# A change to a kernel

A Trainium2 kernel in Tile for eight cores. Each change is traced through the code before it is run; then its result is given, and at the end why.

## The inputs

From the reference program:

~~~python
kernel_name = 'mk_decoder_postln_d1_seqx_r4_4fc5f6'
~~~

The reference program's inputs, by name, type and shape, before any split over the cores:

~~~text
x: bfloat16 [2, 512, 1024]
ctx_4096: bfloat16 [2, 1024, 1024]
L0_attn_wq: bfloat16 [4096, 1024]
L0_attn_wk: bfloat16 [1024, 1024]
L0_attn_wv: bfloat16 [1024, 1024]
L0_attn_wo: bfloat16 [1024, 4096]
L0_xattn_x1_scale: bfloat16 [1]
L0_xattn_x1_zp: bfloat16 [1]
L0_xattn_x2_scale: bfloat16 [1]
L0_xattn_x2_zp: bfloat16 [1]
L0_ffn_w_gate: bfloat16 [2752, 1024]
L0_ffn_w_up: bfloat16 [2752, 1024]
L0_ffn_w_down: bfloat16 [1024, 2752]
~~~

## The kernel

This version passes the check below.

~~~python
import concourse.bass as bass
from concourse import mybir
from concourse.masks import make_identity
BF = mybir.dt.bfloat16
F32 = mybir.dt.float32
I16 = mybir.dt.int16
U8 = mybir.dt.uint8
ALU = mybir.AluOpType
ACTF = mybir.ActivationFunctionType
AX = mybir.AxisListType
ENG = mybir.EngineType
G8 = [list(range(8))]
ORDER = """
warm kA0 vA0 kA0e:a vA0e:a kA1 q00 kA1e:a q01 q00e:a q03 q01e:a sc q02 q03e:a u0s q02e:a u1s u0m q11 u1m u0x
kB q11e:v u1x u0n u2s kBe:v u0t u2m u3s u0y:a q13 u3m u2x q10 u1n q13e:a u2n u1t q10e:a u0p u1y:v u3x u4s vA1
u0o:v u4m u2t vA1e:a vB u2y:a u3n u4x u2p fq0:v u3t u2o:v u1p vBe:a u5s u4n u1o:a q12 u3y:a fq2:v fq5:a fq2b
u5m u3p q12e:a u4t u3o:a u7s u4y:a w013 u7m u5x w012 w011 w013e:v u7x u5n u6s w003 w011e:v w012e:a u6m u5t
w003e:a u4p u5y:a w010 u7n u6x w001 w010e:v fq5b u7t rs001 u4o:a fq0b u7y:a w002 u6n w001e:a u5p fq3:v w002e:a
u6t u5o:a fq7:v w000 u6y:a fq7b u7p fq6:v w000e:a u6p u7o:a fq6b rs000 u6o:a fq3b fq1:a w103 fq4:v w100
w103e:a fq4b fq1b w112 w100e:a w102 m0a w112e:a w113 w102e:a m0b w113e:a w101 m0c rs011 w110 w101e:a m0d m0e
w111 w110e:a w111e:a m0f m0g:a rs010 m0h m0i m1a m0j m0k m1b m1c m0l m0m m1d m0n m0o m1e m0p:a ag0 m1f m1g:a
m1h m1i g02 m1j g02s p02 m1k m1l m1m m1n m1o p02t g00 m1p:a p02g ag1 p02c p00 g00s g01 p00t p00g p00c g11 g01s
p01 g11s p11 p01t p01g p01c g12 p11t p11g p11c d001 g12s p12 d001e:a d003 p12t d002 p12g d003e:v p12c d000
d002e:a g10 d000e:a rs100 p10 g10s d013 p10t d012 p10g d013e:v p10c d011 d012e:a d010 d011e:a d112 d010e:a
d111 rs101 d112e:a d110 d111e:a d113 d110e:a d102 d113e:a d101 d102e:a d100 d101e:a f0a d103 d100e:v f0b rs110
d103e:a rs111 f0c f0d f0e f0f f1a f0g f1b f2a f1c f2b o0 f1d f2c f1e f2d f1f f2e f1g f2f f2g o1 o2
""".split()
ALL = ("core_a", "core_b", "hbm")
def input_shard_spec():
    return {
        "ctx_4096": ("core_a", None, None),
        "L0_attn_wq": (ALL, None),
        "L0_attn_wk": (ALL, None),
        "L0_attn_wv": (ALL, None),
        "L0_attn_wo": (None, ALL),
        "L0_ffn_w_gate": (ALL, None),
        "L0_ffn_w_up": (ALL, None),
        "L0_ffn_w_down": (None, ALL),
    }
def kernel(tc, ins, outs):
    nc = tc.nc
    x, ctx, out = ins["x"], ins["ctx_4096"], outs[0]
    wq, wk, wv, wo = (ins["L0_attn_" + n] for n in ("wq", "wk", "wv", "wo"))
    wg, wu, wd = (ins["L0_ffn_w_" + n] for n in ("gate", "up", "down"))
    sb = tc.sbuf_pool(name="sb", bufs=1)
    wk2 = tc.sbuf_pool(name="wk2", bufs=2)
    psS = tc.psum_pool(name="psS", bufs=2)
    psM = tc.psum_pool(name="psM", bufs=3)
    psT = tc.psum_pool(name="psT", bufs=1)
    man = tc.manual_schedule(engines={ENG.PE, ENG.DVE, ENG.Activation, ENG.SP, ENG.Pool})
    with sb as sb, wk2 as wp, psS as psS, psM as psM, psT as psT, man:
        xT = [sb.tile([128, 8, 512], BF, name=f"xT{h}", tag=f"xT{h}") for h in range(2)]
        wqT = sb.tile([128, 8, 512], BF, name="wqT")
        wkT = sb.tile([128, 8, 128], BF, name="wkT")
        wvT = sb.tile([128, 8, 128], BF, name="wvT")
        woT = sb.tile([128, 4, 1024], BF, name="woT")
        wgT = sb.tile([128, 8, 384], BF, name="wgT")
        wuT = sb.tile([128, 8, 384], BF, name="wuT")
        wdT = sb.tile([128, 3, 1024], BF, name="wdT")
        KT = sb.tile([128, 2, 512], BF, name="KT")
        V = sb.tile([128, 2, 4, 128], BF, name="V")
        cr = sb.tile([128, 8, 1024], BF, name="cr", tag="big0")
        cq = sb.tile([128, 8, 1024], BF, name="cq", tag="big1")
        xo = [sb.tile([128, 512], BF, name=f"xo{h}") for h in range(2)]
        QT = [sb.tile([128, 4, 512], BF, name=f"QT{h}") for h in range(2)]
        OT = [sb.tile([128, 4, 512], BF, name=f"OT{h}") for h in range(2)]
        red = [[sb.tile([128, 512], BF, name=f"red{i}{h}") for h in range(2)] for i in range(2)]
        part = [sb.tile([128, 4, 1024], BF, name=f"part{h}") for h in range(2)]
        x2f = [sb.tile([128, 512], F32, name=f"x2f{h}") for h in range(2)]
        allx = [None, None]
        ident = sb.tile([128, 128], BF, name="ident")
        make_identity(nc, ident[:])
        mask = sb.tile([128, 256], F32, name="mask")
        nc.gpsimd.memset(mask[:], 0.0)
        nc.gpsimd.affine_select(out=mask[:], in_=mask[:], compare_op=ALU.is_ge, fill=1e30,
                                base=128, pattern=[[-1, 256]], channel_multiplier=1)
        nc.gpsimd.affine_select(out=mask[:], in_=mask[:], compare_op=ALU.is_ge, fill=1e30,
                                base=-1, pattern=[[1, 256]], channel_multiplier=-1)
        mhalf = sb.tile([128, 1], F32, name="mhalf")
        nc.gpsimd.memset(mhalf[:], -0.5)
        ones1 = sb.tile([1, 128], F32, name="ones1")
        nc.gpsimd.memset(ones1[:], 1.0)
        eps1 = sb.tile([1, 2], F32, name="eps1")
        nc.gpsimd.memset(eps1[:], 0.0)
        nc.gpsimd.memset(eps1[:, 1:2], 1e-5)
        fold = [sb.tile([128, 128], F32, name=f"fold{h}") for h in range(2)]
        for h in range(2):
            nc.gpsimd.memset(fold[h][:], 0.0)
        for base in (0, 64, -64):
            nc.gpsimd.affine_select(out=fold[0][:], in_=fold[0][:], compare_op=ALU.not_equal, fill=0.5,
                                    base=base, pattern=[[-1, 128]], channel_multiplier=1)
        for q in range(2):
            blk = fold[1][q * 64:(q + 1) * 64, q * 64:(q + 1) * 64]
            for base in (0, 32, -32):
                nc.gpsimd.affine_select(out=blk, in_=blk, compare_op=ALU.not_equal, fill=0.5,
                                        base=base, pattern=[[-1, 64]], channel_multiplier=1)
        perm = sb.tile([128, 2, 16, 2, 2], BF, name="perm")
        nc.gpsimd.memset(perm[:], 0.0)
        for c in range(2):
            nc.gpsimd.affine_select(out=perm[:, c], in_=perm[:, c], compare_op=ALU.not_equal, fill=1.0,
                                    base=-32 * c, pattern=[[-2, 16], [-64, 2], [-1, 2]], channel_multiplier=1)
        mvB = sb.tile([128, 2], F32, name="mvB")
        nc.gpsimd.memset(mvB[:], 0.0)
        def tx(dst, src, eng=None):
            (eng or nc.sync).dma_start_transpose(out=dst, in_=src)
        def tx_x(h, b, eng=None):
            tx(xT[h][:, :, b * 256:(b + 1) * 256], x[b, h * 256:(h + 1) * 256, :], eng)
        tx(wkT[:], wk[:, :])
        tx_x(0, 0)
        tx(wvT[:], wv[:, :])
        tx_x(0, 1)
        for g in range(4):
            tx(wqT[:, :, g * 128:(g + 1) * 128], wq[g * 128:(g + 1) * 128, :])
        tx_x(1, 0)
        tx_x(1, 1)
        tx(woT[:], wo[:, :])
        for d, s in ((wgT, wg), (wuT, wu)):
            tx(d[:, :, 0:256], s[0:256, :])
            tx(d[:, :, 256:384], s[216:344, :])
        tx(wdT[:, 0:2, :], wd[:, 0:256])
        tx(wdT[:, 2:3, :], wd[:, 216:344])
        scb = sb.tile([128, 4], BF, name="scb")
        sc = sb.tile([128, 8], F32, name="sc")
        for j, n in enumerate(("x1_scale", "x1_zp", "x2_scale", "x2_zp")):
            nc.gpsimd.dma_start(out=scb[:, j:j + 1], in_=ins["L0_xattn_" + n][:].partition_broadcast(128))
        for k in range(4):
            nc.sync.dma_start(out=cr[:, 2 * k:2 * k + 2, :], in_=ctx[0, k * 256:(k + 1) * 256, :].rearrange("(a p) d -> p a d", p=128))
        pid = nc.sync.partition_id()
        xrows = x.rearrange("b t d -> (b t) d")
        own = [xrows[bass.ds(pid * 64 + (pid // 4) * 256 + h * 256, 64), :] for h in range(2)]
        for c in range(2):
            nc.sync.dma_start(out=xo[0][c * 64:(c + 1) * 64, :], in_=own[0][:, c * 512:(c + 1) * 512])
        for q in range(2):
            for c in range(2):
                nc.sync.dma_start(out=xo[1][q * 64 + c * 32:q * 64 + c * 32 + 32, :],
                                  in_=own[1][:, c * 512:(c + 1) * 512].rearrange("(i s u) d -> s i u d", s=2, u=2)[q])
        nc.gpsimd.memset(wdT[0:40, 2, :], 0.0)
        def mm512():
            return psM.tile([128, 512], F32, name="mm")
        def ev(eng, dst, src, mul=None):
            if eng == "a":
                if mul is None:
                    nc.scalar.copy(out=dst, in_=src)
                else:
                    nc.scalar.mul(out=dst, in_=src, mul=mul)
            elif mul is None:
                nc.vector.tensor_copy(dst, src)
            else:
                nc.vector.tensor_scalar(out=dst, in0=src, scalar1=mul, scalar2=None, op0=ALU.mult)
        ops = {}
        def op(name, fn):
            ops[name] = fn
        R = {}
        def scalars():
            nc.vector.tensor_copy(sc[:, 0:4], scb[:])
            nc.vector.reciprocal(sc[:, 4:5], sc[:, 0:1])
            nc.vector.reciprocal(sc[:, 5:6], sc[:, 2:3])
            nc.vector.tensor_tensor(out=sc[:, 6:7], in0=sc[:, 0:1], in1=sc[:, 2:3], op=ALU.mult)
        op("sc", scalars)
        def fq_x(k, eng):
            v = wp.tile([128, 1024], I16 if eng == "a" else U8, name="fqv", bufs=3)
            R["fq", k] = v, eng
            if eng == "a":
                nc.scalar.activation(out=v[:], in_=cr[:, k, :], func=ACTF.Relu, scale=sc[:, 5:6], bias=sc[:, 3:4])
            else:
                nc.vector.tensor_scalar(out=v[:], in0=cr[:, k, :], scalar1=sc[:, 5:6], scalar2=sc[:, 3:4], op0=ALU.mult, op1=ALU.add)
        def fq_b(k):
            v, eng = R["fq", k]
            if eng == "a":
                nc.vector.tensor_scalar(out=cq[:, k, :], in0=v[:], scalar1=255.0, scalar2=sc[:, 3:4], op0=ALU.min, op1=ALU.subtract)
            else:
                nc.vector.tensor_scalar(out=cq[:, k, :], in0=v[:], scalar1=sc[:, 3:4], scalar2=None, op0=ALU.subtract)
        for k in range(8):
            op(f"fq{k}", lambda eng, k=k: fq_x(k, eng))
            op(f"fq{k}b", lambda k=k: fq_b(k))
        warm = sb.tile([128, 512], BF, name="warm")
        nc.vector.memset(warm[:], 0.0)
        def warmup():
            ps = mm512()
            for i in range(10):
                nc.tensor.matmul(ps[:], warm[:, 0:128], warm[:], start=True, stop=True)
        op("warm", warmup)
        def kproj(n, h, b0, nb):
            o, N = b0 * 256, nb * 256
            ps = R[n] = mm512()
            for k in range(8):
                nc.tensor.matmul(ps[:, 0:N], wkT[:, k, :], xT[h][:, k, o:o + N], start=k == 0, stop=k == 7)
        def kproj_e(n, h, b0, nb, eng):
            ev(eng, KT[:, b0:b0 + nb, h * 256:(h + 1) * 256], R[n][:, 0:nb * 256].rearrange("p (b t) -> p b t", t=256))
        def vproj(n, h, b0, nb):
            ps = R[n] = mm512()
            for j in range(2 * nb):
                o = (b0 * 2 + j) * 128
                for k in range(8):
                    nc.tensor.matmul(ps[:, j * 128:(j + 1) * 128], xT[h][:, k, o:o + 128],
                                     wvT[:, k, :], start=k == 0, stop=k == 7)
        def vproj_e(n, h, b0, nb, eng):
            ev(eng, V[:, b0:b0 + nb, 2 * h:2 * h + 2, :], R[n][:, 0:256 * nb].rearrange("p (b t n) -> p b t n", t=2, n=128))
        for s, h, b0, nb in (("A0", 0, 0, 1), ("A1", 0, 1, 1), ("B", 1, 0, 2)):
            op("k" + s, lambda a=("k" + s, h, b0, nb): kproj(*a))
            op("k" + s + "e", lambda eng, a=("k" + s, h, b0, nb): kproj_e(*a, eng))
            op("v" + s, lambda a=("v" + s, h, b0, nb): vproj(*a))
            op("v" + s + "e", lambda eng, a=("v" + s, h, b0, nb): vproj_e(*a, eng))
        def qproj(h, g):
            ps = R["q", h, g] = mm512()
            for k in range(8):
                nc.tensor.matmul(ps[:], wqT[:, k, g * 128:(g + 1) * 128], xT[h][:, k, :], start=k == 0, stop=k == 7)
        def qproj_e(h, g, eng):
            ev(eng, QT[h][:, g, :], R["q", h, g][:], -128.0 ** -0.5)
        for h in range(2):
            for g in range(4):
                op(f"q{h}{g}", lambda h=h, g=g: qproj(h, g))
                op(f"q{h}{g}e", lambda eng, h=h, g=g: qproj_e(h, g, eng))
        class Unit:
            def __init__(self, h, b, gp):
                self.h, self.b, self.gp = h, b, gp
                self.m0 = [128 if 2 * h + qh == 0 else 0 for qh in range(2)]
            def s1(self):
                h, b, gp = self.h, self.b, self.gp
                S = self.S = psS.tile([128, 4, 256], F32, name="S")
                for qh in range(2):
                    m0, qb = self.m0[qh], 2 * h + qh
                    for g in range(2):
                        nc.tensor.matmul(S[:, 2 * qh + g, m0:256], QT[h][:, 2 * gp + g, b * 256 + qh * 128:b * 256 + qh * 128 + 128],
                                         KT[:, b, qb * 128 - 128 + m0:qb * 128 + 128], start=True, stop=True, skip_group_check=True)
            def max(self):
                nm = self.nm = wp.tile([128, 4], F32, name="nm", bufs=6)
                for g in range(4):
                    v = self.S[:, g, self.m0[g // 2]:256]
                    nc.vector.tensor_tensor_reduce(out=v, in0=v, in1=mask[:, self.m0[g // 2]:256], scale=1.0, scalar=3e38,
                                                   op0=ALU.add, op1=ALU.min, accum_out=nm[:, g:g + 1])
            def exp(self):
                P = self.P = wp.tile([128, 4, 256], BF, name="P")
                sm = self.sm = wp.tile([128, 4], F32, name="sm", bufs=6)
                for g in range(4):
                    m = self.m0[g // 2]
                    nc.scalar.activation(out=P[:, g, m:256], in_=self.S[:, g, m:256], func=ACTF.Exp, bias=self.nm[:, g:g + 1],
                                         scale=-1.0, accum_out=sm[:, g:g + 1])
            def norm(self):
                P = self.P
                rs = wp.tile([128, 4], F32, name="rs", bufs=6)
                nc.vector.reciprocal(rs[:], self.sm[:])
                for g in range(4):
                    m = self.m0[g // 2]
                    nc.vector.tensor_scalar(out=P[:, g, m:256], in0=P[:, g, m:256], scalar1=rs[:, g:g + 1], scalar2=None, op0=ALU.mult)
            def tr(self):
                P, m0 = self.P, self.m0
                PTp = self.PTp = psT.tile([128, 2, 4, 128], BF, name="pt")
                for n in (1, 0):
                    for g in range(4):
                        if n * 128 >= m0[g // 2]:
                            nc.tensor.transpose(PTp[:, n, g, :], P[:, g, n * 128:(n + 1) * 128], ident[:])
            def tr_e(self, eng):
                PT, PTp = wp.tile([128, 2, 4, 128], BF, name="PTs"), self.PTp
                self.PT = PT
                if self.h == 0:
                    ev(eng, PT[:, 1], PTp[:, 1])
                    ev(eng, PT[:, 0, 2:4], PTp[:, 0, 2:4])
                else:
                    ev(eng, PT[:], PTp[:])
            def pv(self):
                h, b, gp = self.h, self.b, self.gp
                po = self.po = mm512()
                for qh in range(2):
                    qb = 2 * h + qh
                    ns = [n for n in range(2) if n * 128 >= self.m0[qh]]
                    for n in ns:
                        nc.tensor.matmul(po[:, qh * 256:(qh + 1) * 256], V[:, b, qb - 1 + n, :],
                                         self.PT[:, n, 2 * qh:2 * qh + 2, :].rearrange("p g q -> p (g q)"),
                                         start=n == ns[0], stop=n == 1)
            def pv_e(self, eng):
                h, b, gp = self.h, self.b, self.gp
                ev(eng, OT[h][:, 2 * gp:2 * gp + 2, b * 256:(b + 1) * 256].rearrange("p g (t q) -> p g t q", t=2),
                   self.po[:].rearrange("p (t g q) -> p g t q", t=2, g=2))
        for i, (h, gp, b) in enumerate((h, gp, b) for h in range(2) for gp in range(2) for b in range(2)):
            u = Unit(h, b, gp)
            for s, f in zip("smxntypo", (u.s1, u.max, u.exp, u.norm, u.tr, u.tr_e, u.pv, u.pv_e)):
                op(f"u{i}{s}", f)
        def tsel(ap, t):
            return ap.rearrange("p (j t) -> p j t", t=4)[:, :, t]
        turn = [0]
        def coll(**kw):
            turn[0] += 1
            return tc.collective(replica_groups=G8, sems=1, stream=f"s{turn[0] % 3}", **kw)
        def rs_piece(i, h, c):
            if h == 0:
                pieces = [(part[h][:, :, c * 512:(c + 1) * 512], red[i][h][c * 64:(c + 1) * 64, :])]
            else:
                pieces = [(part[h][:, 2 * c:2 * c + 2, d * 512:(d + 1) * 512], red[i][h][c * 64 + d * 32:c * 64 + d * 32 + 32, :])
                          for d in range(2)]
            srcs, dsts = [p[0] for p in pieces], [p[1] for p in pieces]
            with coll(shared_outs=dsts, shared_ins=srcs) as cc:
                (s,) = cc.sems
                inc = 0
                for src, dst in pieces:
                    inc += cc.remote_dma_broadcast_einops(dst, src, remote_sem=s, reduce="R (S i) t d -> S (i t) d", op=ALU.add, sizes={"S": 8})
                cc.wait_inc(s, inc, acquire=dsts, acquire_for_writing=srcs)
        def proj(n, h, lhs, rhsT, nk, c, t):
            ps = R[n] = mm512()
            for k in range(nk):
                nc.tensor.matmul(ps[:], tsel(lhs[:, k, :], t), rhsT[:, k, c * 512:(c + 1) * 512], start=k == 0, stop=k == nk - 1)
        def proj_e(n, h, c, t, eng, mul=None):
            ev(eng, part[h][:, t, c * 512:(c + 1) * 512], R[n][:], mul)
        for h in range(2):
            for c in range(2):
                for t in range(4):
                    n = f"w{h}{c}{t}"
                    op(n, lambda n=n, h=h, c=c, t=t: proj(n, h, OT[h], woT, 4, c, t))
                    op(n + "e", lambda eng, n=n, h=h, c=c, t=t: proj_e(n, h, c, t, eng))
                    n = f"d{h}{c}{t}"
                    op(n, lambda n=n, h=h, c=c, t=t: proj(n, h, inter[h], wdT, 3, c, t))
                    op(n + "e", lambda eng, n=n, h=h, c=c, t=t: proj_e(n, h, c, t, eng, 128.0))
                for i in range(2):
                    op(f"rs{i}{h}{c}", lambda i=i, h=h, c=c: rs_piece(i, h, c))
        class LN:
            def __init__(self, h, sub=None):
                self.h, self.sub = h, sub
                self.r = slice(0, 128) if sub is None else slice(sub * 64, sub * 64 + 64)
            def stats(self, y):
                self.y, r = y, self.r
                st = wp.tile([128, 6], F32, name="st", bufs=4)
                nc.vector.bn_stats(st[r], y)
                self.mv = wp.tile([128, 2], F32, name="mv", bufs=4) if self.sub is None else mvB
                nc.vector.bn_aggr(self.mv[r], st[r])
            def fold(self):
                fp, r = mm512(), self.r
                self.fp = fp[r, 0:2]
                kw = {} if self.sub is None else dict(tile_position=(0, self.sub * 64), skip_group_check=True)
                nc.tensor.matmul(self.fp, ones1[:, r], eps1[:], start=True, stop=False, **kw)
                nc.tensor.matmul(self.fp, fold[self.h][:, r], self.mv[:], start=False, stop=True, **kw)
            def var(self):
                mv, fp, r = self.mv, self.fp, self.r
                ms = self.ms = wp.tile([128, 4], F32, name="ms", bufs=4)
                nc.vector.tensor_tensor(out=ms[r, 0:1], in0=mv[r, 0:1], in1=fp[:, 0:1], op=ALU.subtract)
                nc.vector.scalar_tensor_tensor(out=ms[r, 1:2], in0=ms[r, 0:1], scalar=ms[r, 0:1], in1=fp[:, 1:2], op0=ALU.mult, op1=ALU.add)
                nc.vector.tensor_copy(ms[r, 3:4], fp[:, 0:1])
            def pow(self):
                r = self.r
                nc.gpsimd.tensor_tensor(out=self.ms[r, 2:3], in0=self.ms[r, 1:2], in1=mhalf[r], op=ALU.pow)
            def norm(self, dst):
                r = self.r
                nc.vector.tensor_scalar(out=dst, in0=self.y, scalar1=self.ms[r, 3:4], scalar2=self.ms[r, 2:3], op0=ALU.subtract, op1=ALU.mult)
        def gather(dst, src):
            with coll(shared_outs=[dst]) as cc:
                (s,) = cc.sems
                inc = cc.remote_dma_broadcast_einops(dst, src, remote_sem=s, repeat="R p f -> S p R f")
                cc.wait_inc(s, inc, acquire=[dst])
        def transp(src):
            tp = psT.tile([128, 4, 128], BF, name="pt")
            for k in range(4):
                nc.tensor.transpose(tp[:, k, :], src[:, k * 128:(k + 1) * 128], ident[:])
            return tp
        class Mid:
            def __init__(self, h):
                self.h, self.l1, self.l2 = h, LN(h), LN(h)
            def a(self):
                h = self.h
                y = wp.tile([128, 512], F32, name="y")
                nc.vector.tensor_tensor(out=y[:], in0=red[0][h][:], in1=xo[h][:], op=ALU.add)
                self.l1.stats(y[:])
            def b(self):
                self.l1.fold()
            def c(self):
                self.l1.var()
            def d(self):
                self.l1.pow()
            def e(self):
                x1 = self.x1 = wp.tile([128, 512], F32, name="x1")
                self.l1.norm(x1[:])
                v = wp.tile([128, 512], U8, name="fqw")
                q1 = self.q1 = wp.tile([128, 512], BF, name="q1")
                nc.vector.tensor_scalar(out=v[:], in0=x1[:], scalar1=sc[:, 4:5], scalar2=sc[:, 1:2], op0=ALU.mult, op1=ALU.add)
                nc.vector.tensor_scalar(out=q1[:], in0=v[:], scalar1=sc[:, 1:2], scalar2=None, op0=ALU.subtract)
            def f(self):
                self.tp = transp(self.q1)
            def g(self, eng):
                self.q1T = wp.tile([128, 4, 128], BF, name="q1T")
                ev(eng, self.q1T[:], self.tp[:])
            def h_(self):
                ps = self.ps = mm512()
                n = 64 if self.h == 0 else 32
                for kk in range(8):
                    for q in range(self.h + 1):
                        o = q * 64 + (kk // 4) * n
                        for c in range(2):
                            p = q * 64 + c * n
                            nc.tensor.matmul(ps[p:p + n, :], self.q1T[:, kk % 4, o:o + n], cq[:, kk, c * 512:(c + 1) * 512],
                                             start=kk == 0, stop=kk == 7, tile_position=(0, p), skip_group_check=True)
            def i(self):
                y2 = wp.tile([128, 512], F32, name="y")
                nc.vector.scalar_tensor_tensor(out=y2[:], in0=self.ps[:], scalar=sc[:, 6:7], in1=self.x1[:], op0=ALU.mult, op1=ALU.add)
                self.l2.stats(y2[:])
            def j(self):
                self.l2.fold()
            def k(self):
                self.l2.var()
            def l(self):
                self.l2.pow()
            def m(self):
                self.x2b = wp.tile([128, 512], BF, name="x2b")
                self.l2.norm(self.x2b[:])
            def n(self):
                self.l2.norm(x2f[self.h][:])
            def o(self):
                if self.h == 0:
                    self.tp = transp(self.x2b)
                else:
                    tp = self.tp = psT.tile([128, 4, 128], F32, name="pt")
                    for k in range(4):
                        nc.tensor.matmul(tp[:, k, :], self.x2b[:, k * 128:(k + 1) * 128],
                                         perm[:].rearrange("p c i s u -> p (c i s u)"), start=True, stop=True)
            def p(self, eng):
                self.x2T = wp.tile([128, 512], BF, name="x2T")
                ev(eng, self.x2T[:], self.tp[:].rearrange("p k c -> p (k c)"))
            def q(self):
                h = self.h
                allx[h] = sb.tile([128, 8, 512], BF, name=f"allx{h}", tag=f"xT{h}")
                gather(allx[h][:], self.x2T[:])
        for h in range(2):
            m = Mid(h)
            for s, f in zip("abcdefghijklmnop", (m.a, m.b, m.c, m.d, m.e, m.f, m.g, m.h_, m.i, m.j, m.k, m.l, m.m, m.n, m.o, m.p)):
                op(f"m{h}{s}", f)
            op(f"ag{h}", m.q)
        def trunc_sign(v, r=slice(0, 128)):
            sg = wp.tile([128, 512], BF, name="sg")
            nc.scalar.activation(out=sg[r], in_=v, func=ACTF.Sign)
            return sg[r]
        def trunc_clip(dst, v, sg, r=slice(0, 128)):
            w = wp.tile([128, 512], I16, name="tw")
            nc.vector.scalar_tensor_tensor(out=w[r], in0=sg, scalar=-(0.5 - 2.0 ** -16), in1=v, op0=ALU.mult, op1=ALU.add)
            nc.vector.tensor_scalar(out=dst, in0=w[r], scalar1=-128.0, scalar2=127.0, op0=ALU.max, op1=ALU.min)
        inter = [None, None]
        class FFN:
            def __init__(self, h, it):
                self.h, self.it = h, it
            def mm(self, w, ps):
                for kk in range(8):
                    o = (kk % 4) * 128 + (kk // 4) * 64
                    nc.tensor.matmul(ps, w[:, kk, self.it * 128:(self.it + 1) * 128], allx[self.h][:, :, o:o + 64],
                                     start=kk == 0, stop=kk == 7, skip_group_check=True)
            def g(self):
                S = psS.tile([128, 4, 256], F32, name="S")
                self.pg = S[:, 0:2, :].rearrange("p a b -> p (a b)")
                self.pu = S[:, 2:4, :].rearrange("p a b -> p (a b)")
                self.mm(wgT, self.pg)
            def gs(self):
                self.sil = wp.tile([128, 512], F32, name="sil")
                nc.scalar.activation(out=self.sil[:], in_=self.pg, func=ACTF.Silu, scale=1.0 / 128.0)
            def p(self):
                self.mm(wuT, self.pu)
            def pt(self):
                if inter[self.h] is None:
                    inter[self.h] = wp.tile([128, 3, 512], BF, name="inter")
                self.v = wp.tile([128, 512], F32, name="vv")
                nc.vector.tensor_tensor(out=self.v[:], in0=self.sil[:], in1=self.pu, op=ALU.mult)
            def pg_(self):
                self.sg = trunc_sign(self.v[:])
            def pc(self):
                trunc_clip(inter[self.h][:, self.it, :], self.v[:], self.sg)
        for h in range(2):
            for it in range(3):
                f = FFN(h, it)
                for s, fn in ((f"g{h}{it}", f.g), (f"g{h}{it}s", f.gs), (f"p{h}{it}", f.p),
                              (f"p{h}{it}t", f.pt), (f"p{h}{it}g", f.pg_), (f"p{h}{it}c", f.pc)):
                    op(s, fn)
        fos = [None, None]
        class Fin:
            def __init__(self, h, sub=None):
                self.h, self.sub, self.l = h, sub, LN(h, sub)
                self.r = self.l.r
            def a(self):
                self.sg = trunc_sign(red[1][self.h][self.r, :], self.r)
            def b(self):
                h, r = self.h, self.r
                dq = wp.tile([128, 512], BF, name="dq")
                trunc_clip(dq[r], red[1][h][r, :], self.sg, r)
                y = wp.tile([128, 512], F32, name="y")
                nc.vector.tensor_tensor(out=y[r], in0=x2f[h][r], in1=dq[r], op=ALU.add)
                self.l.stats(y[r])
            def c(self):
                self.l.fold()
            def d(self):
                self.l.var()
            def e(self):
                self.l.pow()
            def f(self):
                ob = wp.tile([128, 512], BF, name="ob")
                self.ob = ob[self.r]
                self.l.norm(self.ob)
            def g(self):
                h = self.h
                if fos[h] is None:
                    fos[h] = sb.tile([128, 8, 512], BF, name=f"fo{h}", tag=f"big{h}")
                gather(fos[h][self.r], self.ob)
            def out(self):
                h, fo = self.h, fos[self.h]
                for b in range(2):
                    for c in range(2):
                        dst = out[b, h * 256:(h + 1) * 256, c * 512:(c + 1) * 512]
                        src = fo[:, b * 4:(b + 1) * 4, :]
                        if h == 0:
                            nc.sync.dma_start(out=dst.rearrange("(j t) d -> t j d", t=64), in_=src[c * 64:(c + 1) * 64])
                        else:
                            p = self.sub * 64 + c * 32
                            for u in range(2):
                                (nc.sync, nc.scalar)[u].dma_start(
                                    out=dst.rearrange("(j i s u) d -> s u i j d", j=4, s=2, u=2)[self.sub, u],
                                    in_=src[p:p + 32].rearrange("(i u) j d -> u i j d", u=2)[u])
        fins = {}
        for k, h, sub in (("0", 0, None), ("1", 1, 0), ("2", 1, 1)):
            f = fins[k] = Fin(h, sub)
            for s, fn in zip("abcdefg", (f.a, f.b, f.c, f.d, f.e, f.f, f.g)):
                op(f"f{k}{s}", fn)
            op(f"o{k}", f.out)
        for n in ORDER:
            name, _, eng = n.partition(":")
            if eng:
                ops[name](eng)
            else:
                ops[name]()
~~~

## The check

Each version is built for the chip and then run in the instruction-level simulator with its race detector on. The run must end, and the outputs must be finite and agree with the reference within bounds. A version can fail by a data race, a semaphore race, a deadlock, NaN or inf, wrong values, a read of memory that it has not written, or a refusal by the build. The simulator fills memory that was never written with NaN and refuses most reads of bytes that still belong to an earlier tile. Tile gives a tile its slot at its first write; tiles of one tag take their slots in the order in which the code first writes them, while other ready work may be reordered; a deadlock over slots is found when the kernel is built.

## Change 1, to the kernel above

~~~diff
--- before.py
+++ after.py
@@ -11,19 +11,19 @@
 ENG = mybir.EngineType
 G8 = [list(range(8))]
 ORDER = """
-warm kA0 vA0 kA0e:a vA0e:a kA1 q00 kA1e:a q01 q00e:a q03 q01e:a sc q02 q03e:a u0s q02e:a u1s u0m q11 u1m u0x
-kB q11e:v u1x u0n u2s kBe:v u0t u2m u3s u0y:a q13 u3m u2x q10 u1n q13e:a u2n u1t q10e:a u0p u1y:v u3x u4s vA1
-u0o:v u4m u2t vA1e:a vB u2y:a u3n u4x u2p fq0:v u3t u2o:v u1p vBe:a u5s u4n u1o:a q12 u3y:a fq2:v fq5:a fq2b
-u5m u3p q12e:a u4t u3o:a u7s u4y:a w013 u7m u5x w012 w011 w013e:v u7x u5n u6s w003 w011e:v w012e:a u6m u5t
-w003e:a u4p u5y:a w010 u7n u6x w001 w010e:v fq5b u7t rs001 u4o:a fq0b u7y:a w002 u6n w001e:a u5p fq3:v w002e:a
-u6t u5o:a fq7:v w000 u6y:a fq7b u7p fq6:v w000e:a u6p u7o:a fq6b rs000 u6o:a fq3b fq1:a w103 fq4:v w100
-w103e:a fq4b fq1b w112 w100e:a w102 m0a w112e:a w113 w102e:a m0b w113e:a w101 m0c rs011 w110 w101e:a m0d m0e
-w111 w110e:a w111e:a m0f m0g:a rs010 m0h m0i m1a m0j m0k m1b m1c m0l m0m m1d m0n m0o m1e m0p:a ag0 m1f m1g:a
-m1h m1i g02 m1j g02s p02 m1k m1l m1m m1n m1o p02t g00 m1p:a p02g ag1 p02c p00 g00s g01 p00t p00g p00c g11 g01s
-p01 g11s p11 p01t p01g p01c g12 p11t p11g p11c d001 g12s p12 d001e:a d003 p12t d002 p12g d003e:v p12c d000
-d002e:a g10 d000e:a rs100 p10 g10s d013 p10t d012 p10g d013e:v p10c d011 d012e:a d010 d011e:a d112 d010e:a
-d111 rs101 d112e:a d110 d111e:a d113 d110e:a d102 d113e:a d101 d102e:a d100 d101e:a f0a d103 d100e:v f0b rs110
-d103e:a rs111 f0c f0d f0e f0f f1a f0g f1b f2a f1c f2b o0 f1d f2c f1e f2d f1f f2e f1g f2f f2g o1 o2
+warm kA0 vA0 kA0e:a vA1 vA0e:a q00 vA1e:a q01 q00e:a kA1 q01e:a u0s kA1e:a sc q02 u0m u0x u1s q02e:v q03 u1m
+u0n u1x q12 q03e:v u1n u0t q12e:a u2s u0y:a q11 u2m u2x u0p q11e:v u1t u0o:v u3s kB u1y:a u3m u2n u3x q10
+kBe:v u3n u2t q10e:a u1p u2y:a u5s u1o:v u4s u5m u3t u2p u3y:a q13 u2o:a fq0:v u5x u4m u3p vB q13e:a fq3:v u4x
+u5n u7s vBe:v u5t u3o:a fq7:v u6s u5y:a w002 u6m w013 w002e:a u4n w012 w013e:a u6x u7m w011 u5p w012e:a u4t
+u6n w011e:a w000 u4y:a u5o:v w010 u7x w000e:v fq7b u6t w010e:v u4p u6y:a u7n w001 rs001 u4o:a fq3b u7t w001e:a
+u6p fq0b u7y:a w003 fq1:v fq2:a u7p w003e:v u6o:a fq2b rs000 u7o:a fq1b w102 fq5:v fq4:a fq5b w110 w102e:a
+fq4b fq6:v w101 w110e:a fq6b w103 w101e:a m0a w100 w103e:a m0b w100e:a w113 m0c rs010 w111 w113e:a m0d m0e
+w112 w111e:a w112e:a m0f m0g:a rs011 m0h m0i m1a m0j m0k m1b m1c m0l m0m m1d m1e m0o m0p:a ag0 m0n m1f m1g:a
+m1h g00 m1i m1j g00s p00 m1k m1l m1n g02 m1m p00t m1o g02s p02 m1p:v p00g ag1 p00c g01 p02t p02g p02c p01 g01s
+g10 p01t p01g p01c g12 g10s d013 g12s d011 d013e:a p12 d011e:a p10 p12t p12g p12c d000 p10t d012 d000e:a p10g
+g11 d012e:v p10c d010 g11s p11 d010e:a rs101 d003 p11t d001 p11g d003e:v p11c d002 d001e:a d002e:a d112 rs100
+d113 d112e:a d102 d113e:a d110 d102e:a d103 d110e:a d111 d103e:a d100 rs111 f0a d111e:v f0b d101 d100e:a
+d101e:a rs110 f0c f0d f2a f0e f0f f2b f0g f1a f1b f2c o0 f2d f1c f2e f2f f1d f2g f1e f1f f1g o2 o1
 """.split()
 ALL = ("core_a", "core_b", "hbm")
 def input_shard_spec():
@@ -98,7 +98,7 @@
         nc.gpsimd.memset(perm[:], 0.0)
         for c in range(2):
             nc.gpsimd.affine_select(out=perm[:, c], in_=perm[:, c], compare_op=ALU.not_equal, fill=1.0,
-                                    base=-32 * c, pattern=[[-2, 16], [-64, 2], [-1, 2]], channel_multiplier=1)
+                                    base=-64 * c, pattern=[[-2, 16], [-32, 2], [-1, 2]], channel_multiplier=1)
         mvB = sb.tile([128, 2], F32, name="mvB")
         nc.gpsimd.memset(mvB[:], 0.0)
         def tx(dst, src, eng=None):
@@ -127,13 +127,10 @@
             nc.sync.dma_start(out=cr[:, 2 * k:2 * k + 2, :], in_=ctx[0, k * 256:(k + 1) * 256, :].rearrange("(a p) d -> p a d", p=128))
         pid = nc.sync.partition_id()
         xrows = x.rearrange("b t d -> (b t) d")
-        own = [xrows[bass.ds(pid * 64 + (pid // 4) * 256 + h * 256, 64), :] for h in range(2)]
-        for c in range(2):
-            nc.sync.dma_start(out=xo[0][c * 64:(c + 1) * 64, :], in_=own[0][:, c * 512:(c + 1) * 512])
-        for q in range(2):
+        for h in range(2):
             for c in range(2):
-                nc.sync.dma_start(out=xo[1][q * 64 + c * 32:q * 64 + c * 32 + 32, :],
-                                  in_=own[1][:, c * 512:(c + 1) * 512].rearrange("(i s u) d -> s i u d", s=2, u=2)[q])
+                nc.sync.dma_start(out=xo[h][c * 64:(c + 1) * 64, :],
+                                  in_=xrows[bass.ds(pid * 64 + (pid // 4) * 256 + h * 256, 64), c * 512:(c + 1) * 512])
         nc.gpsimd.memset(wdT[0:40, 2, :], 0.0)
         def mm512():
             return psM.tile([128, 512], F32, name="mm")
@@ -283,7 +280,7 @@
             turn[0] += 1
             return tc.collective(replica_groups=G8, sems=1, stream=f"s{turn[0] % 3}", **kw)
         def rs_piece(i, h, c):
-            if h == 0:
+            if h == 0 or i == 0:
                 pieces = [(part[h][:, :, c * 512:(c + 1) * 512], red[i][h][c * 64:(c + 1) * 64, :])]
             else:
                 pieces = [(part[h][:, 2 * c:2 * c + 2, d * 512:(d + 1) * 512], red[i][h][c * 64 + d * 32:c * 64 + d * 32 + 32, :])
@@ -327,7 +324,7 @@
                 self.fp = fp[r, 0:2]
                 kw = {} if self.sub is None else dict(tile_position=(0, self.sub * 64), skip_group_check=True)
                 nc.tensor.matmul(self.fp, ones1[:, r], eps1[:], start=True, stop=False, **kw)
-                nc.tensor.matmul(self.fp, fold[self.h][:, r], self.mv[:], start=False, stop=True, **kw)
+                nc.tensor.matmul(self.fp, fold[0 if self.sub is None else 1][:, r], self.mv[:], start=False, stop=True, **kw)
             def var(self):
                 mv, fp, r = self.mv, self.fp, self.r
                 ms = self.ms = wp.tile([128, 4], F32, name="ms", bufs=4)
@@ -378,14 +375,12 @@
                 ev(eng, self.q1T[:], self.tp[:])
             def h_(self):
                 ps = self.ps = mm512()
-                n = 64 if self.h == 0 else 32
                 for kk in range(8):
-                    for q in range(self.h + 1):
-                        o = q * 64 + (kk // 4) * n
-                        for c in range(2):
-                            p = q * 64 + c * n
-                            nc.tensor.matmul(ps[p:p + n, :], self.q1T[:, kk % 4, o:o + n], cq[:, kk, c * 512:(c + 1) * 512],
-                                             start=kk == 0, stop=kk == 7, tile_position=(0, p), skip_group_check=True)
+                    o = (kk // 4) * 64
+                    for c in range(2):
+                        p = c * 64
+                        nc.tensor.matmul(ps[p:p + 64, :], self.q1T[:, kk % 4, o:o + 64], cq[:, kk, c * 512:(c + 1) * 512],
+                                         start=kk == 0, stop=kk == 7, tile_position=(0, p), skip_group_check=True)
             def i(self):
                 y2 = wp.tile([128, 512], F32, name="y")
                 nc.vector.scalar_tensor_tensor(out=y2[:], in0=self.ps[:], scalar=sc[:, 6:7], in1=self.x1[:], op0=ALU.mult, op1=ALU.add)
@@ -400,7 +395,14 @@
                 self.x2b = wp.tile([128, 512], BF, name="x2b")
                 self.l2.norm(self.x2b[:])
             def n(self):
-                self.l2.norm(x2f[self.h][:])
+                if self.h == 0:
+                    self.l2.norm(x2f[0][:])
+                    return
+                y, ms = self.l2.y, self.l2.ms
+                for c in range(2):
+                    for q in range(2):
+                        i, o = slice(c * 64 + q * 32, c * 64 + q * 32 + 32), slice(q * 64 + c * 32, q * 64 + c * 32 + 32)
+                        nc.vector.tensor_scalar(out=x2f[1][o], in0=y[i], scalar1=ms[i, 3:4], scalar2=ms[i, 2:3], op0=ALU.subtract, op1=ALU.mult)
             def o(self):
                 if self.h == 0:
                     self.tp = transp(self.x2b)
@@ -494,18 +496,12 @@
                 gather(fos[h][self.r], self.ob)
             def out(self):
                 h, fo = self.h, fos[self.h]
+                n, p0, sub = (64, 0, 0) if h == 0 else (32, self.sub * 64, self.sub)
                 for b in range(2):
                     for c in range(2):
-                        dst = out[b, h * 256:(h + 1) * 256, c * 512:(c + 1) * 512]
-                        src = fo[:, b * 4:(b + 1) * 4, :]
-                        if h == 0:
-                            nc.sync.dma_start(out=dst.rearrange("(j t) d -> t j d", t=64), in_=src[c * 64:(c + 1) * 64])
-                        else:
-                            p = self.sub * 64 + c * 32
-                            for u in range(2):
-                                (nc.sync, nc.scalar)[u].dma_start(
-                                    out=dst.rearrange("(j i s u) d -> s u i j d", j=4, s=2, u=2)[self.sub, u],
-                                    in_=src[p:p + 32].rearrange("(i u) j d -> u i j d", u=2)[u])
+                        eng = nc.sync if c == 0 or h == 0 else nc.scalar
+                        dst = out[b, h * 256:(h + 1) * 256, c * 512:(c + 1) * 512].rearrange("(j s t) d -> s t j d", j=4, t=n)[sub]
+                        eng.dma_start(out=dst, in_=fo[p0 + c * n:p0 + (c + 1) * n, b * 4:(b + 1) * 4, :])
         fins = {}
         for k, h, sub in (("0", 0, None), ("1", 1, 0), ("2", 1, 1)):
             f = fins[k] = Fin(h, sub)
~~~

### Trace

1. The diff, hunk by hunk.
 - `ORDER`: a new issue order and new evacuation engines; touches every slot tag.
 - `perm`: base `-64 * c`, middle step `-32`.
 - `xo` loads: both halves now land as rows `c*64 + tok`.
 - `rs_piece`: the single-piece form also for i=0, h=1; touches `red[0][1]`, `part[1]`.
 - `LN.fold`: picks `fold[0]` unless `sub` is set.
 - `Mid.h_`: 64-row output tiles for both halves, in one `mm` bank.
 - `Mid.n`: for h=1, four 32-partition writes into `x2f[1]`.
 - `Fin.out`: one DMA per (b, c), on SP or Activation.

2. ORDER, attention inputs. Units run u0=(h0,gp0,b0), u1=(h0,gp0,b1), u2, u3 with gp1, u4..u7 with h=1. `u0s` needs q00e, q01e, kA0e: all earlier. `u1s` needs kA1e: earlier. `u2s` follows q02e and q03e. `u5s`, first of h=1, follows q10e, q11e, kBe. `u7s` follows q12e and q13e. `u1p` follows vA1e; the first h=1 `pv`, u5p, follows vBe. `w002` comes after u3o, the last `OT[0]` write, and `w102` after u7o. No name is missing or doubled.

3. Can a tag deadlock over slots? `mm` has 3. Live count: vA0, kA0 make 2, kA0e leaves 1; later q13, u3p, vB make 3, and q13e, vBe follow before the next allocation, w002. w012, w011, u5p make 3, then w012e and w011e before w000. w003, u6p, u7p make 3, then w003e, u6o, u7o before w102. Never 4. `S` has 2: u2s after u0x, u3s after u1x, u5s after u2x, u4s after u3x, u7s after u5x, u6s after u4x. In the FFN, g01 follows p00t, g10 follows p02t, g12 follows p01t, g11 follows p12t and p10t.

4. Other tags. `P` is first written u0,u1,u2,u3,u5,u4,u6,u7: u2x after u0t, u5x after u2t, u4x after u3t, u6x after u5t, u7x after u4t. `PTs`: u2y after u0p, u5y after u2p, u6y after u5p, u7y after u4p. `pt`, one slot, always has its `y` before the next `t`; m0o, m0p precede m1f. `fqv`, three slots: fq0, fq3, fq7, then 7b, 3b, 0b; afterwards at most two live. `y`: m1i takes m1a's slot, whose last reader is m1e; m0i's last reader is m0n, now moved after ag0 but still before m1f; f2b takes m1i's, read last by m1m; f1b follows f0f. `sil`: g01s after p00t, g10s after p02t, g12s after p01t, g11s after p10t. `vv`: p01t after p00c, p11t after p12c. No circular wait.

5. Do the collectives start after their sources? `rs001` follows w010e..w013e; `rs000` follows w000e..w003e. `rs010` now takes `part[1][:, :, 0:512]`, so needs w100e..w103e: the last, w100e, is just before. `rs011` needs w110e..w113e, the last being w112e. For i=1, h=1 the two-piece form stays: `rs111` needs d102, d103, d112, d113 evacuated, all earlier; `rs110` needs d100, d101, d110, d111, and d101e stands before it. `f2a` reads rows 64..127 after rs111, `f1a` rows 0..63 after rs110. All cores share one program, so the stream rotation agrees.

6. Row layout of half 1 up to x2. `part` partition p, slot t is token 4p+t, and `(i t)` gives row c*64 + tok in `red[0][1]`. `xo[1]` uses the same row. The channel halves of one token are then 64 apart, and `fold[0]` pairs p with p±64: the right average. In `h_`, kk=0 reads `q1T` columns 0..63, kk=4 columns 64..127; outputs are partitions 0..63 and 64..127. PSUM bits are per bank × quadrant, as the Trainium skill's PSUM page says, so the c=1 `start` at partitions 64..127 does not clear the c=0 sum.

7. Does `perm` still give the order that the later code expects? The one sits at p = 64c + 2i + 32s + u for column (c,i,s,u), column position 4i+2s+u. So token 32s+2i+u moves to position 4i+2s+u. Examples: c=0,i=0,s=1,u=0: token 32 to position 2; i=15,s=1,u=1: token 63 to position 63; i=8,s=0: token 16 to position 32. Each p occurs once.

8. After the down projection, position 4i+2s+u has t=2s+u, and the piece c=s places it at row s*64 + d*32 + 2i+u. By step 7 that is token 32s + (2i+u). `Mid.n` copies row c*64+q*32+r (token 32q+r) to q*64+c*32+r: 0→0, 32→64, 64→32, 96→96. The residual `x2f[1]` and `red[1][1]` hold the same token and channel, and all 128 rows are written. For `sub` set, `fold[1]` pairs rows 32 apart within 64: still this layout.

9. Are the four shifted writes legal? Each is a `tensor_scalar` with one SBUF tensor, both pointer scalars F32 and in the input's quadrant, and an output starting in another quadrant for two of them. The VectorE page of the Trainium skill models input and output start quadrants separately and confines its hang to two SBUF tensor inputs in different quadrants; here there is one. Starts are 0, 32, 64, 96 with 32 partitions. m1n follows m1l, which writes `ms` column 2, and m1k, which writes column 3.

10. `out`. For h=1, `"(j s t) d -> s t j d"` with j=4, t=32 gives s=2, token 64j+32*sub+t; the source row sub*64+c*32+t holds that. Both sides are [32,4,512]. For h=0, t=64 gives s=1, index 0, and [64,4,512]. Each output element is written once.

11. `f2b` comes before `f1b` on `mvB`, which was zeroed; f2c reads all 128 rows, but the block diagonal of `fold[1]` multiplies the other 64 by zero, and they are finite. `fos[1]` is made at f2g, after m1h has read `cq`; o2 and o1 follow both gathers.

12. Weighing: the riskiest new access is the cross-quadrant write to `x2f[1]`, together with the permutation it must match; it is closed by `base=-64 * c, pattern=[[-2, 16], [-32, 2], [-1, 2]]` meeting the two-piece `rs_piece`. The slot order closes as well. The forecast is that the version passes.

Verdict before the run: it passes the check (chance of passing: 88 in 100).

### Result

The version passed the check.

## Why change 1 passed

A near version produced NaN or inf:

~~~text
concourse.bass_interp.WorkerFailure: Worker process crashed during simulation: 1 (exit code 1), 2 (exit code 1), 3 (exit code 1), 4 (exit code 1), 7 (exit code 1), 8 (exit code 1)
Worker 1 raised bass_rust.NonfiniteError: red01_131 has 16384 nan elements, 25%
(The other workers' errors are in this exception's `raised`, and on stderr.)
~~~

From that version to this one:

~~~diff
--- before.py
+++ after.py
@@ -12,17 +12,17 @@
 G8 = [list(range(8))]
 ORDER = """
-warm kA0 vA0 kA0e:a vA0e:a kA1 q00 kA1e:a q01 q00e:a q03 q01e:a sc q02 q03e:a u0s q02e:a u1s u0m q11 u1m u0x
-kB q11e:v u1x u0n u2s kBe:v u0t u2m u3s u0y:a q13 u3m u2x q10 u1n q13e:a u2n u1t q10e:a u0p u1y:v u3x u4s vA1
-u0o:v u4m u2t vA1e:a vB u2y:a u3n u4x u2p fq0:v u3t u2o:v u1p vBe:a u5s u4n u1o:a q12 u3y:a fq2:v fq5:a fq2b
-u5m u3p q12e:a u4t u3o:a u7s u4y:a w013 u7m u5x w012 w011 w013e:v u7x u5n u6s w003 w011e:v w012e:a u6m u5t
-w003e:a u4p u5y:a w010 u7n u6x w001 w010e:v fq5b u7t rs001 u4o:a fq0b u7y:a w002 u6n w001e:a u5p fq3:v w002e:a
-u6t u5o:a fq7:v w000 u6y:a fq7b u7p fq6:v w000e:a u6p u7o:a fq6b rs000 u6o:a fq3b fq1:a w103 fq4:v w100
-w103e:a fq4b fq1b w112 w100e:a w102 m0a w112e:a w113 w102e:a m0b w113e:a w101 m0c rs011 w110 w101e:a m0d m0e
-w111 w110e:a w111e:a m0f m0g:a rs010 m0h m0i m1a m0j m0k m1b m1c m0l m0m m1d m0n m0o m1e m0p:a ag0 m1f m1g:a
-m1h m1i g02 m1j g02s p02 m1k m1l m1m m1n m1o p02t g00 m1p:a p02g ag1 p02c p00 g00s g01 p00t p00g p00c g11 g01s
-p01 g11s p11 p01t p01g p01c g12 p11t p11g p11c d001 g12s p12 d001e:a d003 p12t d002 p12g d003e:v p12c d000
-d002e:a g10 d000e:a rs100 p10 g10s d013 p10t d012 p10g d013e:v p10c d011 d012e:a d010 d011e:a d112 d010e:a
-d111 rs101 d112e:a d110 d111e:a d113 d110e:a d102 d113e:a d101 d102e:a d100 d101e:a f0a d103 d100e:v f0b rs110
-d103e:a rs111 f0c f0d f0e f0f f1a f0g f1b f2a f1c f2b o0 f1d f2c f1e f2d f1f f2e f1g f2f f2g o1 o2
+warm kA0 vA0 kA0e:a vA1 vA0e:a q00 vA1e:a q01 q00e:a kA1 q01e:a u0s kA1e:a sc q02 u0m u0x u1s q02e:v q03 u1m
+u0n u1x q12 q03e:v u1n u0t q12e:a u2s u0y:a q11 u2m u2x u0p q11e:v u1t u0o:v u3s kB u1y:a u3m u2n u3x q10
+kBe:v u3n u2t q10e:a u1p u2y:a u5s u1o:v u4s u5m u3t u2p u3y:a q13 u2o:a fq0:v u5x u4m u3p vB q13e:a fq3:v u4x
+u5n u7s vBe:v u5t u3o:a fq7:v u6s u5y:a w002 u6m w013 w002e:a u4n w012 w013e:a u6x u7m w011 u5p w012e:a u4t
+u6n w011e:a w000 u4y:a u5o:v w010 u7x w000e:v fq7b u6t w010e:v u4p u6y:a u7n w001 rs001 u4o:a fq3b u7t w001e:a
+u6p fq0b u7y:a w003 fq1:v fq2:a u7p w003e:v u6o:a fq2b rs000 u7o:a fq1b w102 fq5:v fq4:a fq5b w110 w102e:a
+fq4b fq6:v w101 w110e:a fq6b w103 w101e:a m0a w100 w103e:a m0b w100e:a w113 m0c rs010 w111 w113e:a m0d m0e
+w112 w111e:a w112e:a m0f m0g:a rs011 m0h m0i m1a m0j m0k m1b m1c m0l m0m m1d m1e m0o m0p:a ag0 m0n m1f m1g:a
+m1h g00 m1i m1j g00s p00 m1k m1l m1n g02 m1m p00t m1o g02s p02 m1p:v p00g ag1 p00c g01 p02t p02g p02c p01 g01s
+g10 p01t p01g p01c g12 g10s d013 g12s d011 d013e:a p12 d011e:a p10 p12t p12g p12c d000 p10t d012 d000e:a p10g
+g11 d012e:v p10c d010 g11s p11 d010e:a rs101 d003 p11t d001 p11g d003e:v p11c d002 d001e:a d002e:a d112 rs100
+d113 d112e:a d102 d113e:a d110 d102e:a d103 d110e:a d111 d103e:a d100 rs111 f0a d111e:v f0b d101 d100e:a
+d101e:a rs110 f0c f0d f2a f0e f0f f2b f0g f1a f1b f2c o0 f2d f1c f2e f2f f1d f2g f1e f1f f1g o2 o1
 """.split()
 ALL = ("core_a", "core_b", "hbm")
~~~

The risky place is a reduce whose source is regrouped: it keeps its size, but now takes all four t slots of one channel half instead of two slots of both. With `if h == 0 or i == 0:`, `rs011` pulls `part[1][:, :, 512:1024]`, all four t slots, so `w110e`, `w111e`, `w112e`, `w113e` must come first in `ORDER`. The new order keeps that: `w110e:a`, `w113e:a`, `w111e:a`, `w112e:a`, then `rs011`; `rs010` likewise follows the evacuations of `w100` to `w103`.

The near version differs only in `ORDER`, which still runs `w112e:a w113 w102e:a m0b w113e:a w101 m0c rs011 w110 w101e:a`, with `w110e:a w111e:a` after it. Slots t=0 and t=1 of channel half 1 were then unwritten, so the simulator's NaN was read. The message fits: `red01` is `red[0][1]`; `rs011` fills 64 rows of 512, 32768 elements; half of each source is unwritten, 16384, which is 25% of 128 × 512.

In the kernel before the change that order was safe, because the h=1 pieces took `part[h][:, 2 * c:2 * c + 2, ...]`: slots 2 and 3 of both channel halves, whose four evacuations stood earlier.

The deciding rule: a read issued before the write in code order gets no dependency on that later write, and, as the check's text says, unwritten memory is NaN.

The trace in hindsight. Step 5 decided it: it lists the four evacuations that the regrouped `rs011` needs and finds the last, `w112e`, ahead of it. The near run shows what happens when two of them come later. Step 12 names the cross-quadrant write to `x2f[1]` as the riskiest access; steps 7 to 9 close it, and the pass settles its values in the simulator. The slot order of steps 3 and 4 closes, and the build accepted it. Behaviour of the shifted writes on a chip: not run.

To carry over. When a reduce's source slice is widened or regrouped in a kernel issued from a hand-written order list, list every evacuation that writes the new slice and check that each precedes the reduce in that list.
